# Rework of the final combine of routed expert rows (buffers, loads, weighing, stores), and a new place for the second chunk's transposes in the attention projections

A Trainium2 kernel in raw Bass, reviewed for correctness before it was run.

## The reference

~~~python
import numpy as np
import jax
import jax.numpy as jnp
def _softmax(x, axis=-1):
    return jax.nn.softmax(x, axis=axis)
def _gelu(x):
    return jax.nn.gelu(x, approximate=True)
def _silu(x):
    return jax.nn.silu(x)
def _sigmoid(x):
    return jax.nn.sigmoid(x)
def _layernorm(x, axis=-1, eps=1e-05):
    m = jnp.mean(x, axis=axis, keepdims=True)
    v = jnp.var(x, axis=axis, keepdims=True)
    return (x - m) / jnp.sqrt(v + eps)
def _scatter_add(tgt, idx, src, axis=0):
    return tgt.at[idx].add(src)
def _segment_sum(src, seg, n):
    return jax.ops.segment_sum(src, seg, n)
kernel_name = 'mk_seq_preln_d1_jaxref_r4_bfeaa9'
def setup_inputs(seed: int=0):
    np.random.seed(seed)
    _w = jnp.asarray
    def _L0_attn_setup():
        import jax, jax.numpy as jnp
        import numpy as np
        from jax import lax
        DIM = 256
        B, N = (4, 1024)
        def _rmsnorm(x, gamma):
            scale = jnp.asarray(x.shape[-1], x.dtype) ** 0.5
            norm = jnp.sqrt(jnp.sum(x * x, axis=-1, keepdims=True))
            return x / jnp.maximum(norm, 1e-12) * scale * gamma
        key = jax.random.key(seed)
        k1, k2 = jax.random.split(key)
        x = jax.random.normal(k1, (B, N, DIM), dtype=jnp.float32)
        w_qkva = jax.random.normal(k2, (3 * DIM, DIM), dtype=jnp.float32) * DIM ** (-0.5)
        gamma = jnp.ones((DIM,), dtype=jnp.float32)
        return {'x': x, 'w_qkva': w_qkva, 'gamma': gamma}
    _L0_attn_in = _L0_attn_setup()
    def _L0_ffn_setup():
        import jax, jax.numpy as jnp
        import numpy as np
        D_MODEL = 256
        HIDDEN = 1024
        NUM_ROUTED = 7
        TOP_K = 2
        def _swiglu(x_flat, wg, wu, wd):
            g = jnp.einsum('nd,edh->enh', x_flat, wg)
            u = jnp.einsum('nd,edh->enh', x_flat, wu)
            h = jax.nn.silu(g) * u
            return jnp.einsum('enh,ehd->end', h, wd)
        key = jax.random.key(seed)
        ks = jax.random.split(key, 8)
        s = 0.02
        return {'x': jax.random.normal(ks[0], (4, 512, D_MODEL), jnp.float32), 'router_w': jax.random.normal(ks[1], (NUM_ROUTED, D_MODEL), jnp.float32) * s, 'w_gate': jax.random.normal(ks[2], (NUM_ROUTED, D_MODEL, HIDDEN), jnp.float32) * s, 'w_up': jax.random.normal(ks[3], (NUM_ROUTED, D_MODEL, HIDDEN), jnp.float32) * s, 'w_down': jax.random.normal(ks[4], (NUM_ROUTED, HIDDEN, D_MODEL), jnp.float32) * s, 'sw_gate': jax.random.normal(ks[5], (1, D_MODEL, HIDDEN), jnp.float32) * s, 'sw_up': jax.random.normal(ks[6], (1, D_MODEL, HIDDEN), jnp.float32) * s, 'sw_down': jax.random.normal(ks[7], (1, HIDDEN, D_MODEL), jnp.float32) * s}
    _L0_ffn_in = _L0_ffn_setup()
    _d = {'L0_attn_x': _L0_attn_in['x'], 'L0_attn_w_qkva': _L0_attn_in['w_qkva'], 'L0_attn_gamma': _L0_attn_in['gamma'], 'L0_ffn_router_w': _L0_ffn_in['router_w'], 'L0_ffn_w_gate': _L0_ffn_in['w_gate'], 'L0_ffn_w_up': _L0_ffn_in['w_up'], 'L0_ffn_w_down': _L0_ffn_in['w_down'], 'L0_ffn_sw_gate': _L0_ffn_in['sw_gate'], 'L0_ffn_sw_up': _L0_ffn_in['sw_up'], 'L0_ffn_sw_down': _L0_ffn_in['sw_down']}
    _x0 = _d['L0_attn_x']
    _d['L0_attn_x'] = jax.random.normal(jax.random.fold_in(jax.random.key(seed), 1), (4, 1024, 256), dtype=_x0.dtype)
    del _x0
    return _d
def reference(L0_attn_x, L0_attn_w_qkva, L0_attn_gamma, L0_ffn_router_w, L0_ffn_w_gate, L0_ffn_w_up, L0_ffn_w_down, L0_ffn_sw_gate, L0_ffn_sw_up, L0_ffn_sw_down):
    def _L0_attn_ref(x, w_qkva, gamma):
        import jax, jax.numpy as jnp
        import numpy as np
        from jax import lax
        DIM = 256
        B, N = (4, 1024)
        def _rmsnorm(x, gamma):
            scale = jnp.asarray(x.shape[-1], x.dtype) ** 0.5
            norm = jnp.sqrt(jnp.sum(x * x, axis=-1, keepdims=True))
            return x / jnp.maximum(norm, 1e-12) * scale * gamma
        h = _rmsnorm(x, gamma)
        qkva = jnp.einsum('bnd,ed->bne', h, w_qkva)
        q, kv, a = jnp.split(qkva, 3, axis=-1)
        a = jax.nn.sigmoid(a)
        def binary_operator(e_i, e_j):
            a_i, kv_i = e_i
            a_j, kv_j = e_j
            return (a_j * a_i, a_j * kv_i + kv_j)
        _, y = lax.associative_scan(binary_operator, (a, kv), axis=1)
        return q * y
    def _L0_ffn_ref(x, router_w, w_gate, w_up, w_down, sw_gate, sw_up, sw_down):
        import jax, jax.numpy as jnp
        import numpy as np
        D_MODEL = 256
        HIDDEN = 1024
        NUM_ROUTED = 7
        TOP_K = 2
        def _swiglu(x_flat, wg, wu, wd):
            g = jnp.einsum('nd,edh->enh', x_flat, wg)
            u = jnp.einsum('nd,edh->enh', x_flat, wu)
            h = jax.nn.silu(g) * u
            return jnp.einsum('enh,ehd->end', h, wd)
        orig_shape = x.shape
        x_flat = x.reshape(-1, orig_shape[-1])
        N = x_flat.shape[0]
        logits = x_flat @ router_w.T
        top_vals, top_idx = jax.lax.top_k(logits, TOP_K)
        top_w = jax.nn.softmax(top_vals, axis=-1)
        combine = jnp.sum(jax.nn.one_hot(top_idx, NUM_ROUTED, dtype=x.dtype) * top_w[..., None], axis=1)
        routed_out = _swiglu(x_flat, w_gate, w_up, w_down)
        mixed = jnp.einsum('end,ne->nd', routed_out, combine)
        shared_out = _swiglu(x_flat, sw_gate, sw_up, sw_down)
        mixed = mixed + jnp.mean(shared_out, axis=0)
        return mixed.reshape(orig_shape)
    x = L0_attn_x
    x = x + _L0_attn_ref(_layernorm(x, axis=-1), L0_attn_w_qkva, L0_attn_gamma)
    x = x + _L0_ffn_ref(_layernorm(x, axis=-1), L0_ffn_router_w, L0_ffn_w_gate, L0_ffn_w_up, L0_ffn_w_down, L0_ffn_sw_gate, L0_ffn_sw_up, L0_ffn_sw_down)
    return x
_drawn_inputs = setup_inputs
def setup_inputs(seed=0):
    import zlib
    import numpy as np
    out = dict(_drawn_inputs(seed))
    spreads = {'L0_attn_gamma': (1.0, 0.2)}
    factors = {'L0_ffn_router_w': 4.691,
     'L0_ffn_w_gate': 3.991,
     'L0_ffn_w_up': 3.944,
     'L0_ffn_w_down': 3.948,
     'L0_ffn_sw_gate': 2.85,
     'L0_ffn_sw_up': 2.817,
     'L0_ffn_sw_down': 2.818}
    for name, (base, spread) in spreads.items():
        noise = np.random.default_rng([zlib.crc32(name.encode()), seed]).standard_normal(out[name].shape)
        drawn = base * np.exp(spread * noise) if base else spread * noise
        out[name] = jnp.asarray(drawn.astype(out[name].dtype))
    for name, factor in factors.items():
        out[name] = (out[name] * factor).astype(out[name].dtype)
    return out
~~~

## The kernel before

This version passed the check below.

Parts that the change does not touch are left out, as marked.

~~~python
from contextlib import ExitStack
import concourse.bass as bass
from concourse import mybir
F32 = mybir.dt.float32
F32R = mybir.dt.float32r
F16 = mybir.dt.float16
I32 = mybir.dt.int32
ALU = mybir.AluOpType
ACT = mybir.ActivationFunctionType
AX_X = mybir.AxisListType.X
P = 128
SLOT = 256
EPS = 1e-5
TINY2 = 1e-24
LOWEST = -3.0e38
def preln_scan_moe_kernel(nc, x, w_qkva, gamma, router_w, w_gate, w_up, w_down,
                          sw_gate, sw_up, sw_down, out):
    B, S, D = x.shape
    E, _, H = w_gate.shape
    N = B * S
    TILES = N // P
    CH = 512
    CT = CH // P
    NC = N // CH
    KD = D // P
    JH = H // P
    EP = 8
    TOP = 2
    ST = SLOT // P
    SHARED = N // SLOT
    SBN = 4
    SA = SHARED - SBN
    BLOCKS = (TOP * N + E * (P - 1)) // P
    NS = E - 1
    ROUTED = (BLOCKS - NS + 1) // 2
    QUAD = 2 * SLOT
    QUADS = 12
    PAIRED = ROUTED - 2 * QUADS
    TURNS = QUADS + PAIRED
    AT_PAIRS, FULL = QUADS * QUAD, ROUTED * SLOT
    THR = N // P
    COLS = NS + ROUTED * ST
    R0 = SA + NS
    LONES = list(range(SA, R0))
    assert SA == 12 and R0 % 2 == 0 and NS % 2 == 0 and TURNS % 2 == 0
    assert PAIRED == 8 and E <= PAIRED and COLS >= BLOCKS
    GT = 8
    OTHERS = [8, 8, 8, 0]
    FROM = [sum(OTHERS[:j]) for j in range(SBN + 1)]
    GOT = ST + max(OTHERS)
    T0 = SA * ST
    assert FROM[SBN] == T0
    WEIGHED = 4
    MIXED = [TOP * (ST + WEIGHED) + WEIGHED, TOP * (2 * ST + WEIGHED) + WEIGHED]
    MIXED += [MIXED[1] + OTHERS[1], MIXED[1] + OTHERS[1] + OTHERS[2]]
    assert OTHERS == 3 * [2 * WEIGHED] + [0]
    CHUNKS = TOP * TILES // GT
    PAIRS = JH // 2
    WPART = KD * H
    assert B == 4 and S == 2 * CH and KD == 2 and WPART == JH * D and SBN % 2 == 0 and E < EP
    x_t = x.rearrange("b (k p) d -> p (b k) d", p=P)
    out_t = out.rearrange("b (k p) d -> p (b k) d", p=P)
    z_dram = nc.dram_tensor("z_rows", [N, D], F32).ap()
    sorted_dram = nc.dram_tensor("sorted_rows", [COLS * P, D], F32).ap()
    y_dram = nc.dram_tensor("expert_rows", [TOP * N + COLS * P, D], F32).ap()
    BK = 32
    NBK = P // BK
    LD = 16 * NBK
    def piece_of(dram, n, size, a):
        v = dram.rearrange("(s b j) (a c) -> s a j b c", b=size // BK, j=BK, a=NBK)
        return v[bass.ds(n, 1), a].rearrange("s j b c -> (s j) b c")
    def rows_of(dram, slot):
        return dram.rearrange("(s t p) d -> s p t d", p=P, t=ST)[bass.ds(slot, 1)].rearrange(
            "a p t d -> p (a t) d")
    with ExitStack() as ctx:
# ... lines 76 to 131 left out
        over_to = sb("over_to", [P, 2], at=hT_at + 12 * KD * CH + 60 * EP)
        w_spare = [sb("w_spare0", [P, 3, WPART], at=w_at[1]), sb("w_spare1", [P, 3, WPART], at=w_at[1] + 12 * WPART)]
        w_lone = [w_spare[i % 2] for i in range(NS)]
        w_raw = [sb(f"w_raw{b}", [P, 3, WPART], at=w_at[b] + 12 * WPART) for b in range(2)]
        xs_lone = sb("xs_lone", [P, 2, KD, QUAD], at=xs_at)
        h_lone = sb("h_lone", [P, JH, SLOT], at=h_at)
        GROUPS = TOP * TILES // 16
        assert 16 * P <= 2048 and GROUPS * COLS <= 512 and 16 % GT == 0 and TILES % 16 == 0
        hot_lo = sb("hot_lo", [P, 2, GT, P], F16, at=w_at[1])
        hot_val = sb("hot_val", [P, 2, GT, COLS], F16, at=w_at[1] + 8 * GT * P)
        in_groups = sb("in_groups", [P, GROUPS, COLS], at=w_at[1] + 12 * GT * P)
        hot_hi = sb("hot_hi", [P, GT, COLS], at=w_at[1] + 24 * GT * P)
        pos_lo = sb("pos_lo", [P, TOP, TILES], at=w_at[1] + 24 * GT * P + 4 * GT * COLS)
        pos_hi = sb("pos_hi", [P, TOP, TILES], at=w_at[1] + 24 * GT * P + 4 * GT * COLS + 4 * TOP * TILES)
        rows_f = sb("rows_f", [P, 2, COLS], at=w_at[1] + 24 * GT * P + 4 * GT * COLS + 8 * TOP * TILES)
        assert 24 * GT * P + 4 * GT * COLS + 8 * TOP * TILES + 8 * COLS <= 4 * TILES * D and COLS <= P
        got = sb("got", [P, 2, GOT, TOP, D], at=w_at[1])
        ident = sb("ident", [P, P])
        below = sb("below", [P, P])
        ones = sb("ones", [P, P])
        count_i = sb("count_i", [P, P + 1], I32, at=w_at[0])
        count_f = sb("count_f", [P, P])
        lane = sb("lane", [P, 1])
        eps = sb("eps", [P, CT])
        power = sb("power", [P, CT])
        r_nat = sb("r_nat", [E, D])
        rT = sb("rT", [P, KD, EP])
        g_nat = sb("g_nat", [KD, P])
        gT = sb("gT", [P, KD])
# ... lines 161 to 174 left out
        DESC, NUMBERS = iota_f[:, 0:EP], iota_f[0:1, EP:EP + TURNS]
        GROUP_AT, VALUES = iota_f[:, 40:40 + GROUPS], iota_f[:, 48:64]
# ... lines 177 to 194 left out
        ps = ctx.enter_context(nc.psum_tensor("ps", [P, 8, 512], F32))
        def sem(name):
            return ctx.enter_context(nc.semaphore(name))
# ... lines 198 to 246 left out
        x_ld = [sem("x_ld0"), sem("x_ld1")]
        xT_psum = sem("xT_psum")
        xhi_ready = sem("xhi_ready")
        x_split = sem("x_split")
        whi_ready = [sem(f"whi_ready{k}") for k in range(3)]
        wlo_ready = [sem(f"wlo_ready{k}") for k in range(3)]
        gu_psum = sem("gu_psum")
        silu_ready = sem("silu_ready")
        gated = sem("gated")
        hhi_ready = sem("hhi_ready")
        h_ready = sem("h_ready")
        down_psum = sem("down_psum")
        down_free = sem("down_free")
        half_added = sem("half_added")
        y_half = sem("y_half")
        y_out = [sem("y_out0"), sem("y_out1")]
        got_in = [sem("got_in0"), sem("got_in1")]
        weighed = sem("weighed")
        summed = sem("summed")
        mixed = sem("mixed")
        outs = sem("outs")
        PARTS = (2, 1, 0)
        PART_BANKS = (0, 1, 6)
        WARM = (14, 4)
        NB0 = R0 + ROUTED
        def slot_of(i):
            return LONES[i] if i < NS else R0 + i - NS
        def lones_before(n):
            return sum(k < n for k in LONES)
        def blocks_of(i):
            return 1 if i < NS else ST
        def col_of(i):
            return i if i < NS else NS + (i - NS) * ST
        def signals(i):
            return 16 * sum(blocks_of(k) for k in range(i % 2, i + 1, 2))
# ... lines 282 to 287 left out
        block = ctx.enter_context(nc.Block())
        def raw_rows(gate, up, down):
            return (gate.rearrange("(p k) h -> p k h", p=P), up.rearrange("(p k) h -> p k h", p=P),
                    down.rearrange("(j p) d -> p j d", p=P))
# ... lines 292 to 296 left out
        def _(sp):
            for half in range(2):
                ts = slice(half * CT // 2, (half + 1) * CT // 2)
                sp.dma_start(resid[:, ts, :], x_t[:, ts, :]).then_inc(x_half[half], 16)
            w_v = w_qkva.rearrange("(e p) d -> p e d", p=P)
            for part in PARTS:
# ... lines 303 to 307 left out
            def load_x(n, slot, dram, par):
                sp.wait_ge(xT_psum, n + 1)
                for a in range(NBK):
                    sp.dma_start(x_rows[a * BK:(a + 1) * BK, par, :, :], piece_of(dram, slot, SLOT, a)
# ... lines 312 to 318 left out
            for g in range(NC - 1):
# ... lines 320 to 323 left out
                if g == NC - 2:
                    sp.wait_ge(q_psum, NC)
                for a in range(NBK):
                    sp.dma_start(z_in[g][a * BK:(a + 1) * BK, :, :], piece_of(z_dram, g, CH, a)
# ... lines 328 to 353 left out
            def load_sorted(i):
                n = slot_of(i)
                sp.wait_ge(xT_psum, n + 1)
                sp.wait_ge(x_put[i % 2], 16 * (i // 2 + 1))
                for a in range(NBK):
# ... lines 359 to 419 left out
                        put_and_load(i * 4 + (2 * u + 4 + par), par, i * 2 + (u + 2))
                    load_gate_up(i * 2 + (u + 2), u, i * 4 + (R0 + 2 * u + 2))
            for j in range(PAIRED):
                r, n, u = QUADS + j, R0 + 2 * QUADS + j, j % 2
                load_down(r + 1, 1 - u, n, shared_rows if r + 1 == TURNS else None)
                if r + 2 <= TURNS:
                    load_gate_up(r + 2, u, n + 1, shared_rows if r + 2 == TURNS else None)
                v = n + 4 - R0
                if v < ROUTED:
                    put_and_load(v, u, v // 2)
                else:
                    load_x(n + 4, SA + v - ROUTED, z_dram, u)
            def store_others(j):
                sp.dma_start(out_t[:, FROM[j]:FROM[j + 1], :], resid[:, FROM[j]:FROM[j + 1], :]).then_inc(outs, 16)
            def store_own(j):
                sp.wait_ge(down_free, j + (NB0 + 2))
                t0 = j * ST + T0
                sp.dma_start(out_t[:, t0:t0 + ST, :], resid[:, t0:t0 + ST, :]).then_inc(outs, 16)
            y_of = y_dram[0:TOP * N].rearrange("(k t p) d -> p k t d", k=TOP, p=P)
            def load_got(j):
                u = j % 2
                for k in range(TOP):
                    sp.dma_start(got[:, u, 0:ST, k, :], y_of[:, k, T0 + j * ST:T0 + (j + 1) * ST, :]
                                 ).then_inc(got_in[u], 16)
                    if OTHERS[j]:
                        sp.dma_start(got[:, u, ST:ST + OTHERS[j], k, :], y_of[:, k, FROM[j]:FROM[j + 1], :]
                                     ).then_inc(got_in[u], 16)
            for u in range(2):
                sp.wait_ge(y_out[u], signals(NS + ROUTED - 2 + u))
            for u in range(2):
                load_got(u)
            sp.wait_ge(mixed, MIXED[0])
            store_others(0)
            load_got(2)
            store_own(0)
            sp.wait_ge(mixed, MIXED[1])
            load_got(3)
            store_own(1)
            for j in (1, 2):
                sp.wait_ge(mixed, MIXED[j + 1])
                store_others(j)
            for j in (2, 3):
                store_own(j)
            sp.wait_ge(outs, 16 * (2 * SBN - 1))
        @block.gpsimd
        def _(pool):
            made = [0]
            def own(ins):
                made[0] += 1
                ins.then_inc(pool_step, 1)
            def step(ins):
                own(ins)
                pool.wait_ge(pool_step, made[0])
            own(pool.memset(ident[:, :], 0.0))
            own(pool.memset(below[:, :], 1.0))
            own(pool.memset(ones[:, :], 1.0))
# ... lines 476 to 493 left out
            def scales1(g):
                ts = slice(g * CT, (g + 1) * CT)
                pool.wait_ge(mv1_ready, g + 1)
                if g == 0:
                    pool.tensor_tensor(scale1[:, ts], var1[:, ts], power[:, :], ALU.pow).then_inc(scaled1, 1)
                    return
                inv_sqrt(scale1[:, ts], var1[:, ts])
# ... lines 501 to 539 left out
            def scatter_y(i):
# ... lines 541 to 544 left out
                for t in range(blocks_of(i)):
                    c = col_of(i) + t
                    pool.indirect_dma_start(
                        y_dram, bass.IndirectOffsetOnAxis(ap=idx_y[:, c:c + 1], axis=0),
                        y_rows[:, i % 2, t, :], None, bounds_check=TOP * N + COLS * P - 1).then_inc(y_out[i % 2], 16)
            pool.wait_ge(listed, 1)
            for i in range(4):
# ... lines 552 to 565 left out
            def gather_ahead(i):
                pool.wait_ge(xT_psum, slot_of(i) + 1)
                gather_x(i)
            for r in range(QUADS):
# ... lines 570 to 584 left out
        def _(act):
# ... lines 586 to 607 left out
            def x_hi(n, h):
                act.wait_ge(xT_psum, n + 3)
                act.activation(unit(xs_hi, h), ps[:, 6, :].rearrange("p (k n) -> p k n", k=KD),
                               ACT.Copy).then_inc(xhi_ready, 1)
# ... lines 612 to 617 left out
            def h_hi_part(g):
                act.wait_ge(hT_psum, g + 1)
                if g >= 2:
                    act.wait_ge(q_psum, g - 1)
                bank = 0 if g else 4
                act.activation(hT_hi[:, g % 2, :, :], ps[:, bank:bank + 2, :], ACT.Copy
# ... lines 624 to 662 left out
            def lone(i, between=()):
# ... lines 664 to 677 left out
                act.activation(y_rows[:, i % 2, 0, :], ps[:, 4, 0:D], ACT.Copy).then_inc(down_free, 1)
            def slot(n, h, r=None, nxt=None, turns=(), early=False, between=()):
                for p in range(PAIRS):
                    q = n * PAIRS + p
# ... lines 682 to 700 left out
                if r is not None:
                    act.wait_ge(down_psum, n + 2)
                    act.wait_ge(y_free, r)
                    act.activation(y_rows[:, h % 2, :, :], ps[:, 4:6, D:2 * D], ACT.Copy).then_inc(y_half, 1)
            def quad(n, h, r=None, nxt=None, turns=((2, 2), (5, 3)), early=False, between=()):
                for j in range(JH):
                    q = n * PAIRS + j
# ... lines 708 to 741 left out
            for i in range(2):
                lone(i)
            lone(2, between={p: lambda p=p: round_w((0, 0, 1, 1)[p], 0, loads_of(0, 0), p % 2) for p in range(4)})
            lone(3, between={p: lambda p=p: round_w(2, 0, loads_of(0, 0), p) for p in range(2)})
            for i in range(4, 6):
                lone(i)
            assert R0 % 4 == 2
            with act.Fori(0, QUADS // 2) as i:
                for u in range(2):
                    quad(i * 4 + (R0 + 2 * u), 2 - 2 * u, r=i * 4 + (NS + 1 + 2 * u),
                         nxt=(1 - u, i * 16 + loads_of(1 - u, u + 1)))
            P0 = R0 + 2 * QUADS
            with act.Fori(0, PAIRED // 4) as i:
                for u in range(4):
                    slot(i * 4 + (P0 + u), (P0 + u) % 4, r=i * 4 + (P0 + u - R0 + NS + 1), turns=((2, 2),),
                         nxt=(1 - u % 2, i * 32 + loads_of(1 - u % 2, QUADS + u + 1)))
            act.wait_ge(mix_ready, TOP)
            def weigh(j, ps_):
                act.wait_ge(got_in[j % 2], (64, 64, 128, 96)[j])
                for p in ps_:
                    t = FROM[j] + p - ST
                    for k in range(TOP):
                        act.activation(got[:, j % 2, p, k, :], got[:, j % 2, p, k, :], ACT.Identity,
                                       scale=mix_w[:, k, t:t + 1]).then_inc(weighed, 1)
            half = ST + WEIGHED
            quad(NB0, NB0 % 4, between={6: lambda: weigh(0, range(half, half + 2)),
                                        7: lambda: weigh(0, range(half + 2, half + WEIGHED))})
            weigh(1, range(ST, ST + OTHERS[1]))
            quad(NB0 + 2, (NB0 + 2) % 4, turns=(), between={
                j: lambda j=j: weigh(2, (ST + j,)) for j in range(OTHERS[2])})
        @block.tensor
        def _(pe):
            pe.wait_ge(consts, 5)
            for _ in range(WARM[0]):
                pe.transpose(ps[:, 3, 0:P], ident[:, :], ident[:, :])
            pe.wait_ge(small_in, 32)
            pe.transpose(ps[:, 7, 0:KD], g_nat[:, :], ident[0:KD, 0:KD])
            for k in range(KD):
                last = pe.transpose(ps[:, 7, KD + k * E:KD + k * E + E],
                                    r_nat[:, :].rearrange("e (p k) -> e k p", k=KD)[:, k],
                                    ident[0:E, 0:E])
            last.then_inc(prep, 1)
            def turn_w(part, bank):
                pe.wait_ge(w_in[part], 16)
                for k in range(KD):
                    for e in range(KD):
                        last = pe.transpose(ps[:, bank, k * D + e * P:k * D + (e + 1) * P],
                                            w_nat[:, part * KD + e, k * P:(k + 1) * P], ident[:, :])
                last.then_inc(prep, 1)
            def turn_first():
# ... lines 792 to 796 left out
                last.then_inc(hT_psum, 1)
            def turn_h(g):
                pe.wait_ge(h_ready1, g)
                pe.wait_ge(hT_split, g)
# ... lines 801 to 808 left out
            def turn_last_z():
# ... lines 810 to 814 left out
                        last = pe.transpose(ps[:, kd, k * P:(k + 1) * P], z[:, kd], ident[:, :])
                last.then_inc(zT_psum, 1)
            def route(g, bank):
                pe.wait_ge(zT_ready, g + 1)
                if g >= 1:
                    pe.wait_ge(lg_ready, g)
                for k in range(CT):
                    for kd in range(KD):
                        last = pe.matmul(ps[:, bank, k * EP:k * EP + E],
                                         zT[g][:, kd, k * P:(k + 1) * P], rT[:, kd, 0:E],
                                         start=kd == 0, stop=kd == KD - 1)
                last.then_inc(lg_psum, 1)
            def project(g, part, bank, signal, first=False):
                c = g % 2
                for e in range(KD):
                    at = e * P
                    terms = [(w, h, kd) for kd in range(KD)
                             for w, h in ((wT_hi, hT_hi), (wT_hi, hT_lo), (wT_lo, hT_hi))]
                    for i, (w, h, kd) in enumerate(terms):
                        if first and e == 0 and i == len(terms) // KD:
                            pe.wait_ge(hT_split, 1)
                        last = pe.matmul(ps[:, bank + e, :], w[:, part, kd, at:at + P], h[:, c, kd, :],
                                         start=i == 0, stop=i == len(terms) - 1)
                last.then_inc(signal, 1)
            def turn_back(g, bank):
                pe.wait_ge(o_ready, g + 1)
                if g >= 1:
                    pe.wait_ge(res_ready, g)
                for k in range(CT):
                    for e in range(KD):
                        at = (k % 2) * D + e * P
                        last = pe.transpose(ps[:, bank + k // 2, at:at + P],
                                            y_sb[:, g % 2, e, k * P:(k + 1) * P], ident[:, :])
                last.then_inc(o_psum, 1)
# ... lines 849 to 854 left out
            for g in range(NC):
                one = 2 + 2 * (g % 2)
                two = 6 - one
                if g == 0:
                    pe.wait_ge(hT_first_lo, 1)
                    pe.wait_ge(wT_split, 1)
                else:
                    pe.wait_ge(hT_split, g + 1)
                    pe.wait_ge(y_ready, g)
                project(g, 2, one, a_psum, first=g == 0)
                if g >= 1:
                    turn_back(g - 1, 6)
                if g >= 3:
                    route(g - 3, 0)
                if g >= 1:
                    pe.wait_ge(o_ready, g)
                if g == 0:
                    pe.wait_ge(wT_split, 2)
                project(g, 1, two, kv_psum)
                if g + 1 < NC:
                    turn_h(g + 1)
                pe.wait_ge(a_ready, g + 1)
                if g == 0:
                    pe.wait_ge(wT_split, 3)
                project(g, 0, one, q_psum)
            def last_back():
                turn_back(NC - 1, 4)
            def last_routes(g):
                pe.wait_ge(res_ready, NC - 1)
                route(g, 7)
            def ranks():
                pe.wait_ge(hot, 1)
                flat = tmp[:, :, :].rearrange("p t e -> p (t e)")
                pe.matmul(ps[:, 7, 0:TILES * EP], below[:, :], flat, start=True, stop=True)
                pe.matmul(ps[:, 7, TILES * EP:2 * TILES * EP], ones[:, :], flat, start=True, stop=True
                          ).then_inc(pre_psum, 1)
            def list_part(c):
# ... lines 892 to 897 left out
                last.then_inc(hot_used, 1)
            def slot(n, h, buf, m=None, between=(), down=None, skip=NS):
                pe.wait_ge(x_split, n - skip + 1)
                if m is not None:
# ... lines 902 to 933 left out
                last.then_inc(down_psum, 1)
            def down_wide(j, both, hi, tiles=range(ST)):
                for t in tiles:
                    pe.matmul(ps[:, 4 + t, :].rearrange("p (b d) -> p b d", d=D),
# ... lines 938 to 941 left out
                return last
            def quad(n, h, buf, m=None, between=(), skip=NS, ahead=2, wide=True):
                pe.wait_ge(x_split, n - skip + 2)
                if m is not None:
# ... lines 946 to 982 left out
            def lone(i):
                n = slot_of(i)
                x = unit(xs_lone, n % 4)
                w = w_lone[i]
                pe.wait_ge(xT_psum, n + 3)
                pe.wait_ge(lone_in[i], 32)
                for p in range(PAIRS):
# ... lines 990 to 1029 left out
        def _(dve):
# ... lines 1031 to 1040 left out
            step(dve.memset(keep[:, :, 0:1], 0.0))
            def collect(g, stats, signal):
                if g >= 1:
                    dve.wait_ge(signal, g)
                for k in range(CT):
                    if signal is mv1_taken and g == 0 and k % 2 == 0:
                        dve.wait_ge(x_half[k // 2], 16)
                    last = dve.bn_stats(stats[:, k, :], resid[:, g * CT + k, :])
                step(last)
            def settle(g, stats, mv, signal):
                for k in range(CT):
                    last = dve.bn_aggr(mv[:, g * CT + k, :], stats[:, k, :])
                last.then_inc(signal, 1)
                dve.wait_ge(signal, g + 1)
            def statistics(g, stats, mv, signal):
                collect(g, stats, signal)
                settle(g, stats, mv, signal)
# ... lines 1058 to 1070 left out
            def first_rows():
                dve.wait_ge(scaled1, 1)
                for t in range(CT):
                    dve.tensor_scalar(z_all[:, t, :], resid[:, t, :], mv1[:, t, 0:1], scale1[:, t:t + 1],
                                      ALU.subtract, ALU.mult).then_inc(h_first, 1)
            def first_lo(kd, rounded, signal):
                dve.wait_ge(rounded, 1)
                dve.tensor_tensor(hT_lo[:, 0, kd, :], ps[:, 4 + kd, :], hT_hi[:, 0, kd, :].bitcast(F32),
                                  ALU.subtract).then_inc(signal, 1)
            def h_lo_part(g):
                dve.wait_ge(hT_rounded, g + 1)
                bank = 0 if g else 4
                dve.tensor_tensor(hT_lo[:, g % 2, :, :], ps[:, bank:bank + 2, :],
                                  hT_hi[:, g % 2, :, :].bitcast(F32), ALU.subtract
                                  ).then_inc(hT_split, 1)
            def residual(g, bank=6, stats=True):
                dve.wait_ge(o_psum, g + 1)
                rows = resid[:, g * CT:(g + 1) * CT, :]
                back = ps[:, bank:bank + 2, :].rearrange("p b (k d) -> p (b k) d", d=D)
                dve.tensor_tensor(rows, back, rows, ALU.add).then_inc(res_ready, 1)
                if stats:
                    statistics2(g)
# ... lines 1093 to 1095 left out
            def turn_z(g):
# ... lines 1097 to 1102 left out
                last.then_inc(zT_ready, 1)
            def take_logits(g, bank):
                dve.wait_ge(lg_psum, g + 1)
                dve.tensor_copy(logits[:, g * CT:(g + 1) * CT, 0:E],
# ... lines 1107 to 1123 left out
            def times_q(g):
                c, q = g % 2, 2 + 2 * (g % 2)
                dve.wait_ge(q_psum, g + 1)
                dve.tensor_tensor(y_sb[:, c, :, :], ps[:, q:q + 2, :], y_sb[:, c, :, :], ALU.mult
                                  ).then_inc(o_ready, 1)
            def turn_x(h, nth):
                dve.wait_ge(x_ld[h % 2], nth)
                for k in range(KD):
                    half = ps[:, 6, k * SLOT:(k + 1) * SLOT]
                    last = dve.transpose(half.rearrange("p (b j) -> p b j", j=BK),
                                         x_rows[:, h % 2, :, :].rearrange("p b (i k) -> p k b i", k=KD)[:, k])
                last.then_inc(xT_psum, 1)
            def turn_lone(h, nth):
                dve.wait_ge(x_ld[h % 2], nth)
                for k in range(KD):
                    last = dve.transpose(unit(xs_lone, h)[:, k, 0:P].rearrange("p (b j) -> p b j", j=BK),
                                         x_rows[:, h % 2, 0:P // BK, :].rearrange("p b (i k) -> p k b i", k=KD)[:, k])
                last.then_inc(xT_psum, 1)
            def x_lo(nth, h):
                dve.wait_ge(xhi_ready, nth)
# ... lines 1144 to 1241 left out
            FAR = float(TOP * N * P)
# ... lines 1243 to 1304 left out
            AT_Q, AT_P = NS, NS + QUADS
# ... lines 1306 to 1360 left out
            def take_lists():
                step(dve.tensor_scalar(rows_f[:, 0, :], rows_f[:, 0, :], -1.0, None, ALU.add))
                step(dve.tensor_scalar(rows_f[:, 1, :], rows_f[:, 0, :], float(N), -float(N), ALU.is_ge, ALU.mult))
                step(dve.tensor_tensor(rows_f[:, 1, :], rows_f[:, 1, :], rows_f[:, 0, :], ALU.add))
                step(dve.tensor_scalar(rows_f[:, 1, :], rows_f[:, 1, :], 0.0, None, ALU.max))
                dve.tensor_copy(idx_x[:, :], rows_f[:, 1, :]).then_inc(listed, 1)
            def take_targets():
                dve.wait_ge(listed, 1)
                step(dve.tensor_scalar(rows_f[:, 1, :], count_f[:, 0:COLS], float(P), float(TOP * N + 1),
                                       ALU.mult, ALU.add))
                step(dve.tensor_tensor(rows_f[:, 1, :], rows_f[:, 1, :], lane[:, 0:1].broadcast_to([P, COLS]),
                                       ALU.add))
                step(dve.scalar_tensor_tensor(out=rows_f[:, 1, :], in0=rows_f[:, 0, :], scalar=0.0,
                                              in1=rows_f[:, 1, :], op0=ALU.is_lt, op1=ALU.mult))
                step(dve.tensor_tensor(rows_f[:, 0, :], rows_f[:, 0, :], rows_f[:, 1, :], ALU.add))
                dve.tensor_copy(idx_y[:, :], rows_f[:, 0, :]).then_inc(listed, 1)
            mixes = [0]
            def mix(j, ps_):
                u = j % 2
                dve.wait_ge(got_in[u], (64, 64, 128, 96)[j])
                first_of = mixes[0]
                for k in range(TOP):
                    for i, p in enumerate(ps_):
                        if k:
                            dve.wait_ge(mixed, first_of + i + 1)
                        t = T0 + j * ST + p if p < ST else FROM[j] + p - ST
                        row = resid[:, t:t + 1, :]
                        mixes[0] += 1
                        dve.scalar_tensor_tensor(out=row, in0=got[:, u, p, k:k + 1, :],
                                                 scalar=mix_w[:, k, t:t + 1], in1=row,
                                                 op0=ALU.mult, op1=ALU.add).then_inc(mixed, 1)
            def split_up(m, buf):
                dve.wait_ge(whi_ready[1], m + 1)
                for half in range(2):
                    split_half(m, buf, half)
            def split_half(m, buf, half):
                cols = slice(half * WPART // 2, (half + 1) * WPART // 2)
                if half == 0:
                    dve.wait_ge(whi_ready[1], m + 1)
                ins = dve.tensor_tensor(w_lo[buf][:, 1, cols], w_raw[buf][:, 1, cols],
                                        w_hi[buf][:, 1, cols].bitcast(F32), ALU.subtract)
                if half:
                    ins.then_inc(wlo_ready[1], 1)
            def loads(n):
                return LD * (n // 2 + 1)
            added = [0]
            def add_wide(n, tile):
                rows = resid[:, tile:tile + ST, :]
                dve.wait_ge(down_psum, n + 2)
                if tile >= T0:
                    dve.wait_ge(mixed, mixes[0])
                added[0] += 1
                dve.tensor_tensor(rows, ps[:, 4:6, 0:D], rows, ALU.add).then_inc(half_added, 1)
                dve.wait_ge(half_added, added[0])
                dve.tensor_tensor(rows, ps[:, 4:6, D:2 * D], rows, ALU.add).then_inc(down_free, 1)
                dve.wait_ge(down_free, n + 2)
            def add_narrow(n, tile):
                rows = resid[:, tile:tile + ST, :]
                dve.wait_ge(down_psum, n + 2)
                if tile >= T0:
                    dve.wait_ge(mixed, mixes[0])
                dve.tensor_tensor(rows, ps[:, 6, :].rearrange("p (t d) -> p t d", d=D), rows, ALU.add
                                  ).then_inc(down_free, 1)
                dve.wait_ge(down_free, n + 2)
            def gate(n, at, par, early, skip, up):
                q = n * PAIRS + at
                hq = (n - skip) * PAIRS + at
                dve.wait_ge(silu_ready, q + 1)
                dve.wait_ge(h_ready, hq + (1 if early else 2))
                dve.tensor_tensor(h32_of(par, early), up, silu[:, par, :, :], ALU.mult).then_inc(gated, 1)
            def rest(n, at, par, early, skip, out, hi):
# ... lines 1432 to 1434 left out
            def turn(n, h, ahead, nth, skip, kind):
                if kind == "lone":
                    turn_lone((h + ahead) % 4, nth)
                else:
                    dve.wait_ge(x_split, n + ahead - skip)
                    dve.wait_ge(down_free, n + 1)
                    turn_x((h + ahead) % 4, nth)
            def slot(n, h, turns=(), nxt=None, routed=None, shared=None, early=False, between=(), skip=NS):
                for p in range(PAIRS):
                    par = p % 2
# ... lines 1445 to 1462 left out
                if routed is not None:
                    dve.wait_ge(y_half, routed)
                    dve.tensor_tensor(y_rows[:, h % 2, :, :], ps[:, 4:6, 0:D], y_rows[:, h % 2, :, :], ALU.add
                                      ).then_inc(down_free, 1)
            def quad(n, h, turns=(), kind="pair", nxt=None, routed=None, shared=None, early=False, between=(), skip=NS):
                for j in range(JH):
                    par = j % 2
# ... lines 1470 to 1553 left out
            for i in range(3):
                lone(i)
            lone(3, between={2: lambda: split_half(1, 0, 0), 3: lambda: split_half(1, 0, 1)})
            for i in range(4, 6):
                lone(i)
            with dve.Fori(0, QUADS // 2) as i:
                for u in range(2):
                    nth = i * (2 * LD) + loads(R0 + 2 * u + 2)
                    quad(i * 4 + (R0 + 2 * u), 2 - 2 * u, turns=((1, 2, nth), (4, 3, nth)),
                         nxt=(i * 2 + (u + 2), 1 - u), routed=i * 4 + (2 * u + 1))
            P0 = R0 + 2 * QUADS
            with dve.Fori(0, PAIRED // 4) as i:
                for u in range(4):
                    slot(i * 4 + (P0 + u), (P0 + u) % 4, turns=((1, 2, i * (2 * LD) + loads(P0 + u + 2)),),
                         nxt=(i * 4 + (QUADS + u + 2), 1 - u % 2), routed=i * 4 + (2 * QUADS + u + 1))
            dve.wait_ge(mix_ready, TOP)
            def rows_of_weighed(j, p0):
                t = FROM[j] + p0 - ST
                return resid[:, t:t + WEIGHED, :], got[:, j % 2, p0:p0 + WEIGHED, 0, :], got[:, j % 2, p0:p0 + WEIGHED, 1, :]
            def sum_weighed(j, p0, nth):
                rows, a, b = rows_of_weighed(j, p0)
                dve.wait_ge(weighed, TOP * WEIGHED * nth)
                dve.tensor_tensor(a, a, b, ALU.add).then_inc(summed, 1)
            def add_weighed(j, p0, nth):
                rows, a, b = rows_of_weighed(j, p0)
                dve.wait_ge(summed, nth)
                mixes[0] += WEIGHED
                dve.tensor_tensor(rows, rows, a, ALU.add).then_inc(mixed, WEIGHED)
            half = ST + WEIGHED
            quad(NB0, NB0 % 4, turns=ahead_of(NB0), shared=SA, between={
                6: lambda: mix(0, (0,)), 7: lambda: mix(0, (1,)),
                "down": lambda: (mix(0, range(ST, half)), sum_weighed(0, half, 1), add_weighed(0, half, 1)),
                "half": lambda: mix(1, (0, 1))})
            quad(NB0 + 2, (NB0 + 2) % 4, shared=SA + 2, between={
                0: lambda: sum_weighed(1, ST, 2), 1: lambda: add_weighed(1, ST, 2),
                2: lambda: sum_weighed(1, half, 3), 3: lambda: add_weighed(1, half, 3),
                5: lambda: sum_weighed(2, ST, 4), 6: lambda: add_weighed(2, ST, 4),
                "down": lambda: (sum_weighed(2, half, 5), add_weighed(2, half, 5), mix(2, (0, 1))),
                "half": lambda: mix(3, (0, 1))})
_INS = ['L0_attn_x', 'L0_attn_w_qkva', 'L0_attn_gamma', 'L0_ffn_router_w', 'L0_ffn_w_gate',
        'L0_ffn_w_up', 'L0_ffn_w_down', 'L0_ffn_sw_gate', 'L0_ffn_sw_up', 'L0_ffn_sw_down']
def kernel(**inputs):
    import numpy as _np
    import concourse.bacc as _bacc
    from concourse import mybir as _mybir
    from concourse.bass_utils import run_bass_kernel_spmd as _run
    nc = _bacc.Bacc("TRN2", target_bir_lowering=False, num_devices=1)
    arrays, args = {}, []
    for name in _INS:
        a = _np.ascontiguousarray(inputs[name])
        arrays[f"in_{name}_dram"] = a
        args.append(nc.dram_tensor(f"in_{name}_dram", a.shape, _mybir.dt.from_np(a.dtype), kind="ExternalInput").ap())
    shape = inputs['L0_attn_x'].shape
    args.append(nc.dram_tensor("out_0_dram", shape, _mybir.dt.float32, kind="ExternalOutput").ap())
# ... lines 1608 to 1611 left out
~~~

## The change

The two small rotating `got` buffers become one area that holds the routed rows of all 24 early tiles, loaded in six batches of four with a semaphore each. The last eight tiles get two small buffers, `own_got`, over the row-load and expert-output buffers once those are idle. ScalarE can then weigh tiles without waiting for slots to be released, and finished tiles are stored in smaller groups. On TensorE, the transposes for attention chunk 1 move into the middle of chunk 0's q projection, so that half of that projection runs before chunk 1's rows are needed.

~~~diff
--- before.py
+++ after.py
@@ -44,17 +44,14 @@
     LONES = list(range(SA, R0))
     assert SA == 12 and R0 % 2 == 0 and NS % 2 == 0 and TURNS % 2 == 0
     assert PAIRED == 8 and E <= PAIRED and COLS >= BLOCKS
     GT = 8
-    OTHERS = [8, 8, 8, 0]
-    FROM = [sum(OTHERS[:j]) for j in range(SBN + 1)]
-    GOT = ST + max(OTHERS)
     T0 = SA * ST
-    assert FROM[SBN] == T0
-    WEIGHED = 4
-    MIXED = [TOP * (ST + WEIGHED) + WEIGHED, TOP * (2 * ST + WEIGHED) + WEIGHED]
-    MIXED += [MIXED[1] + OTHERS[1], MIXED[1] + OTHERS[1] + OTHERS[2]]
-    assert OTHERS == 3 * [2 * WEIGHED] + [0]
+    BATCH = 4
+    BATCHES = T0 // BATCH
+    OWN = TOP * ST
+    MIXED = [2 * OWN + BATCH * (b + 1) for b in range(5)] + [4 * OWN + BATCH * 6]
+    assert BATCHES == 6 and SBN == 4
     CHUNKS = TOP * TILES // GT
     PAIRS = JH // 2
     WPART = KD * H
     assert B == 4 and S == 2 * CH and KD == 2 and WPART == JH * D and SBN % 2 == 0 and E < EP
@@ -144,9 +141,11 @@
         pos_lo = sb("pos_lo", [P, TOP, TILES], at=w_at[1] + 24 * GT * P + 4 * GT * COLS)
         pos_hi = sb("pos_hi", [P, TOP, TILES], at=w_at[1] + 24 * GT * P + 4 * GT * COLS + 4 * TOP * TILES)
         rows_f = sb("rows_f", [P, 2, COLS], at=w_at[1] + 24 * GT * P + 4 * GT * COLS + 8 * TOP * TILES)
         assert 24 * GT * P + 4 * GT * COLS + 8 * TOP * TILES + 8 * COLS <= 4 * TILES * D and COLS <= P
-        got = sb("got", [P, 2, GOT, TOP, D], at=w_at[1])
+        got = sb("got", [P, T0, TOP, D], at=w_at[1])
+        own_got = [sb("own_got0", [P, ST, TOP, D], at=rows_at), sb("own_got1", [P, ST, TOP, D], at=y_at)]
+        assert 4 * T0 * TOP * D <= 24 * WPART
         ident = sb("ident", [P, P])
         below = sb("below", [P, P])
         ones = sb("ones", [P, P])
         count_i = sb("count_i", [P, P + 1], I32, at=w_at[0])
@@ -259,9 +258,10 @@
         down_free = sem("down_free")
         half_added = sem("half_added")
         y_half = sem("y_half")
         y_out = [sem("y_out0"), sem("y_out1")]
-        got_in = [sem("got_in0"), sem("got_in1")]
+        got_in = [sem(f"got_in{b}") for b in range(BATCHES)]
+        own_in = [sem(f"own_in{j}") for j in range(SBN)]
         weighed = sem("weighed")
         summed = sem("summed")
         mixed = sem("mixed")
         outs = sem("outs")
@@ -428,40 +428,47 @@
                 if v < ROUTED:
                     put_and_load(v, u, v // 2)
                 else:
                     load_x(n + 4, SA + v - ROUTED, z_dram, u)
-            def store_others(j):
-                sp.dma_start(out_t[:, FROM[j]:FROM[j + 1], :], resid[:, FROM[j]:FROM[j + 1], :]).then_inc(outs, 16)
+            def store_tiles(t0, t1):
+                sp.dma_start(out_t[:, t0:t1, :], resid[:, t0:t1, :]).then_inc(outs, 16)
             def store_own(j):
                 sp.wait_ge(down_free, j + (NB0 + 2))
-                t0 = j * ST + T0
-                sp.dma_start(out_t[:, t0:t0 + ST, :], resid[:, t0:t0 + ST, :]).then_inc(outs, 16)
+                store_tiles(T0 + j * ST, T0 + (j + 1) * ST)
             y_of = y_dram[0:TOP * N].rearrange("(k t p) d -> p k t d", k=TOP, p=P)
-            def load_got(j):
-                u = j % 2
+            def load_got(b):
+                ts = slice(b * BATCH, (b + 1) * BATCH)
                 for k in range(TOP):
-                    sp.dma_start(got[:, u, 0:ST, k, :], y_of[:, k, T0 + j * ST:T0 + (j + 1) * ST, :]
-                                 ).then_inc(got_in[u], 16)
-                    if OTHERS[j]:
-                        sp.dma_start(got[:, u, ST:ST + OTHERS[j], k, :], y_of[:, k, FROM[j]:FROM[j + 1], :]
-                                     ).then_inc(got_in[u], 16)
+                    sp.dma_start(got[:, ts, k, :], y_of[:, k, ts, :]).then_inc(got_in[b], 16)
+            def load_own(j):
+                for k in range(TOP):
+                    sp.dma_start(own_got[j % 2][:, :, k, :], y_of[:, k, T0 + j * ST:T0 + (j + 1) * ST, :]
+                                 ).then_inc(own_in[j], 16)
             for u in range(2):
                 sp.wait_ge(y_out[u], signals(NS + ROUTED - 2 + u))
-            for u in range(2):
-                load_got(u)
-            sp.wait_ge(mixed, MIXED[0])
-            store_others(0)
-            load_got(2)
-            store_own(0)
+            load_got(0)
+            sp.wait_ge(xT_psum, NB0 + SBN + 2)
+            load_own(0)
+            load_got(1)
+            load_own(1)
+            for b in range(2, BATCHES):
+                load_got(b)
+            for j in range(2, SBN):
+                sp.wait_ge(mixed, TOP * ST * (j - 1))
+                load_own(j)
             sp.wait_ge(mixed, MIXED[1])
-            load_got(3)
-            store_own(1)
-            for j in (1, 2):
-                sp.wait_ge(mixed, MIXED[j + 1])
-                store_others(j)
-            for j in (2, 3):
+            store_tiles(0, 2 * BATCH)
+            for j in range(2):
                 store_own(j)
-            sp.wait_ge(outs, 16 * (2 * SBN - 1))
+            sp.wait_ge(mixed, MIXED[3])
+            store_tiles(2 * BATCH, 4 * BATCH)
+            sp.wait_ge(mixed, MIXED[4])
+            store_tiles(4 * BATCH, 5 * BATCH)
+            store_own(2)
+            sp.wait_ge(mixed, MIXED[5])
+            store_tiles(5 * BATCH, 6 * BATCH)
+            store_own(3)
+            sp.wait_ge(outs, 16 * 8)
         @block.gpsimd
         def _(pool):
             made = [0]
             def own(ins):
@@ -755,21 +762,18 @@
                 for u in range(4):
                     slot(i * 4 + (P0 + u), (P0 + u) % 4, r=i * 4 + (P0 + u - R0 + NS + 1), turns=((2, 2),),
                          nxt=(1 - u % 2, i * 32 + loads_of(1 - u % 2, QUADS + u + 1)))
             act.wait_ge(mix_ready, TOP)
-            def weigh(j, ps_):
-                act.wait_ge(got_in[j % 2], (64, 64, 128, 96)[j])
-                for p in ps_:
-                    t = FROM[j] + p - ST
+            def weigh(tiles):
+                for t in tiles:
+                    act.wait_ge(got_in[t // BATCH], 16 * TOP)
                     for k in range(TOP):
-                        act.activation(got[:, j % 2, p, k, :], got[:, j % 2, p, k, :], ACT.Identity,
+                        act.activation(got[:, t, k, :], got[:, t, k, :], ACT.Identity,
                                        scale=mix_w[:, k, t:t + 1]).then_inc(weighed, 1)
-            half = ST + WEIGHED
-            quad(NB0, NB0 % 4, between={6: lambda: weigh(0, range(half, half + 2)),
-                                        7: lambda: weigh(0, range(half + 2, half + WEIGHED))})
-            weigh(1, range(ST, ST + OTHERS[1]))
-            quad(NB0 + 2, (NB0 + 2) % 4, turns=(), between={
-                j: lambda j=j: weigh(2, (ST + j,)) for j in range(OTHERS[2])})
+            quad(NB0, NB0 % 4, between={j: lambda j=j: weigh((j - 4,)) for j in range(4, JH)})
+            weigh(range(4, 13))
+            quad(NB0 + 2, (NB0 + 2) % 4, turns=(), between={j: lambda j=j: weigh((13 + j,)) for j in range(JH - 1)})
+            weigh(range(20, T0))
         @block.tensor
         def _(pe):
             pe.wait_ge(consts, 5)
             for _ in range(WARM[0]):
@@ -823,11 +827,13 @@
                         last = pe.matmul(ps[:, bank, k * EP:k * EP + E],
                                          zT[g][:, kd, k * P:(k + 1) * P], rT[:, kd, 0:E],
                                          start=kd == 0, stop=kd == KD - 1)
                 last.then_inc(lg_psum, 1)
-            def project(g, part, bank, signal, first=False):
+            def project(g, part, bank, signal, first=False, between=None):
                 c = g % 2
                 for e in range(KD):
+                    if e and between is not None:
+                        between()
                     at = e * P
                     terms = [(w, h, kd) for kd in range(KD)
                              for w, h in ((wT_hi, hT_hi), (wT_hi, hT_lo), (wT_lo, hT_hi))]
                     for i, (w, h, kd) in enumerate(terms):
@@ -870,14 +876,14 @@
                     pe.wait_ge(o_ready, g)
                 if g == 0:
                     pe.wait_ge(wT_split, 2)
                 project(g, 1, two, kv_psum)
-                if g + 1 < NC:
+                if 1 <= g < NC - 1:
                     turn_h(g + 1)
                 pe.wait_ge(a_ready, g + 1)
                 if g == 0:
                     pe.wait_ge(wT_split, 3)
-                project(g, 0, one, q_psum)
+                project(g, 0, one, q_psum, between=(lambda: turn_h(1)) if g == 0 else None)
             def last_back():
                 turn_back(NC - 1, 4)
             def last_routes(g):
                 pe.wait_ge(res_ready, NC - 1)
@@ -1374,20 +1380,19 @@
                                               in1=rows_f[:, 1, :], op0=ALU.is_lt, op1=ALU.mult))
                 step(dve.tensor_tensor(rows_f[:, 0, :], rows_f[:, 0, :], rows_f[:, 1, :], ALU.add))
                 dve.tensor_copy(idx_y[:, :], rows_f[:, 0, :]).then_inc(listed, 1)
             mixes = [0]
-            def mix(j, ps_):
-                u = j % 2
-                dve.wait_ge(got_in[u], (64, 64, 128, 96)[j])
+            def mix_own(j, ps_):
+                dve.wait_ge(own_in[j], 16 * TOP)
                 first_of = mixes[0]
                 for k in range(TOP):
                     for i, p in enumerate(ps_):
                         if k:
                             dve.wait_ge(mixed, first_of + i + 1)
-                        t = T0 + j * ST + p if p < ST else FROM[j] + p - ST
+                        t = T0 + j * ST + p
                         row = resid[:, t:t + 1, :]
                         mixes[0] += 1
-                        dve.scalar_tensor_tensor(out=row, in0=got[:, u, p, k:k + 1, :],
+                        dve.scalar_tensor_tensor(out=row, in0=own_got[j % 2][:, p, k:k + 1, :],
                                                  scalar=mix_w[:, k, t:t + 1], in1=row,
                                                  op0=ALU.mult, op1=ALU.add).then_inc(mixed, 1)
             def split_up(m, buf):
                 dve.wait_ge(whi_ready[1], m + 1)
@@ -1566,31 +1571,28 @@
                 for u in range(4):
                     slot(i * 4 + (P0 + u), (P0 + u) % 4, turns=((1, 2, i * (2 * LD) + loads(P0 + u + 2)),),
                          nxt=(i * 4 + (QUADS + u + 2), 1 - u % 2), routed=i * 4 + (2 * QUADS + u + 1))
             dve.wait_ge(mix_ready, TOP)
-            def rows_of_weighed(j, p0):
-                t = FROM[j] + p0 - ST
-                return resid[:, t:t + WEIGHED, :], got[:, j % 2, p0:p0 + WEIGHED, 0, :], got[:, j % 2, p0:p0 + WEIGHED, 1, :]
-            def sum_weighed(j, p0, nth):
-                rows, a, b = rows_of_weighed(j, p0)
-                dve.wait_ge(weighed, TOP * WEIGHED * nth)
-                dve.tensor_tensor(a, a, b, ALU.add).then_inc(summed, 1)
-            def add_weighed(j, p0, nth):
-                rows, a, b = rows_of_weighed(j, p0)
-                dve.wait_ge(summed, nth)
-                mixes[0] += WEIGHED
-                dve.tensor_tensor(rows, rows, a, ALU.add).then_inc(mixed, WEIGHED)
-            half = ST + WEIGHED
+            def sum_weighed(b):
+                ts = slice(b * BATCH, (b + 1) * BATCH)
+                dve.wait_ge(weighed, TOP * BATCH * (b + 1))
+                dve.tensor_tensor(got[:, ts, 0, :], got[:, ts, 0, :], got[:, ts, 1, :], ALU.add).then_inc(summed, 1)
+            def add_weighed(b):
+                ts = slice(b * BATCH, (b + 1) * BATCH)
+                dve.wait_ge(summed, b + 1)
+                mixes[0] += BATCH
+                dve.tensor_tensor(resid[:, ts, :], resid[:, ts, :], got[:, ts, 0, :], ALU.add).then_inc(mixed, BATCH)
+            def mix_weighed(b):
+                sum_weighed(b)
+                add_weighed(b)
             quad(NB0, NB0 % 4, turns=ahead_of(NB0), shared=SA, between={
-                6: lambda: mix(0, (0,)), 7: lambda: mix(0, (1,)),
-                "down": lambda: (mix(0, range(ST, half)), sum_weighed(0, half, 1), add_weighed(0, half, 1)),
-                "half": lambda: mix(1, (0, 1))})
+                6: lambda: mix_own(0, (0,)), 7: lambda: mix_own(0, (1,)),
+                "down": lambda: (mix_own(1, (0, 1)), mix_weighed(0)), "half": lambda: mix_weighed(1)})
             quad(NB0 + 2, (NB0 + 2) % 4, shared=SA + 2, between={
-                0: lambda: sum_weighed(1, ST, 2), 1: lambda: add_weighed(1, ST, 2),
-                2: lambda: sum_weighed(1, half, 3), 3: lambda: add_weighed(1, half, 3),
-                5: lambda: sum_weighed(2, ST, 4), 6: lambda: add_weighed(2, ST, 4),
-                "down": lambda: (sum_weighed(2, half, 5), add_weighed(2, half, 5), mix(2, (0, 1))),
-                "half": lambda: mix(3, (0, 1))})
+                0: lambda: sum_weighed(2), 1: lambda: add_weighed(2),
+                3: lambda: sum_weighed(3), 4: lambda: add_weighed(3),
+                7: lambda: sum_weighed(4),
+                "down": lambda: (add_weighed(4), mix_own(2, (0, 1)), mix_own(3, (0, 1))), "half": lambda: mix_weighed(5)})
 _INS = ['L0_attn_x', 'L0_attn_w_qkva', 'L0_attn_gamma', 'L0_ffn_router_w', 'L0_ffn_w_gate',
         'L0_ffn_w_up', 'L0_ffn_w_down', 'L0_ffn_sw_gate', 'L0_ffn_sw_up', 'L0_ffn_sw_down']
 def kernel(**inputs):
     import numpy as _np
~~~

## The check

The check is the build for the chip, then a run in the instruction-level simulator with its race detector on. The run must end, and the outputs must be finite and agree with the reference within bounds. The ways it can end:

A. it passes
B. a data race: two accesses to the same memory (SBUF, PSUM or DRAM) that nothing orders, a PSUM bank conflict among them
C. a semaphore race: a wait that different increments can meet, or an increment or clear that is not ordered with a wait and can change what the wait sees
D. deadlock or hang: instructions wait on each other for ever, whether the build finds the cycle, the simulator stops, or the run times out
E. NaN or inf turns up in an output or on the way
F. wrong values: finite, but they differ from the reference by more than the check allows
G. a read of memory that was never written or still holds another tile's data, or an access out of bounds
H. the build refuses the kernel: no space, an operand or instruction that the hardware rules do not allow, or a check of the builder such as low-precision accumulation
I. the chip stops the program with an error

## The review, before the run

Constants: NS=6, R0=18, ROUTED=32, NB0=50, T0=24, ST=2, TOP=2, BATCH=4, MIXED=[12,16,20,24,28,40].

**`got` over weight buffer 1.** It takes 24·2·256·4 = 49152 bytes, exactly 24·WPART. It therefore now also covers the last 8 KiB, the `down` part of `w_raw[1]`.
- Turn 19 is the last user of buffer 1. The shared turn 20 goes to buffer 0: `load_down(r + 1, 1 - u, ...)` with r=19, u=1. `if r + 2 <= TURNS` stops any later load.
- Both `y_out` waits precede `load_got(0)`. The last scatter follows the last routed down matmul, so the TensorE reads are over.

**`own_got0` over the row buffer.** `sp.wait_ge(xT_psum, NB0 + SBN + 2)` asks for 56. `x_hi` and `lone` both wait `n + 3` for slot n, so the last slot, 53, gives 56. The count is reachable and means every row read is done. The second shared quad has no turns. The size is 4096 bytes, equal to `x_rows`; that `rows_at` is its address is inferred from hidden lines.

**`own_got1` over `y_rows`.** All scatters are complete by the `y_out` waits. The last two quads pass no `r` or `routed`, so nothing writes `y_rows` again.

**Reuse of `own_got`.** `load_own(2)` waits `mixed` 4, which is own 0's four increments. `load_own(3)` waits 8, after own 1. Each `own_in[j]` and `got_in[b]` receives two DMAs and is waited at its full 32.

**`mixed`, all from VectorE in order.**
- Own 0 gives 4, own 1 gives 8, batches 0 and 1 give 12 and 16, batches 2 to 4 give 20, 24 and 28. Own 2 and 3 give 32 and 36, and batch 5 gives 40.
- The stores wait 16 for tiles 0–7, 24 for 8–15, 28 for 16–19 and 40 for 20–23. All match.
- The k=1 waits use `first_of + i + 1`, correct for each call. `add_wide` and `add_narrow` wait the running `mixes[0]`, so own rows are ordered with the shared adds.
- Eight stores match `outs` 16·8.

**`weighed` and `summed`.** ScalarE covers tiles 0–3, 4–12, 13–19 and 20–23: 48 increments in tile order. Batch b waits 8(b+1). `sum_weighed(3)` at j=3 needs tile 15 (ScalarE j=2), and `sum_weighed(4)` at j=7 needs tile 19 (j=6). `summed` reaches b+1 before each add.

**Cycles in the tail.**
- ScalarE stops at j=4 of quad NB0 for `got_in[0]`. That load is issued before the `xT_psum` wait, so it needs only `y_out`.
- VectorE needs `own_in[0]` at j=6; in the usual pattern its last row transposes come at j=4.
- The remaining `got` loads have no `mixed` wait before them, so ScalarE never depends on VectorE's mixing.
- `mix_weighed(1)` at "half" needs ScalarE's work after the quad. ScalarE's quad has no `r` tail waiting on VectorE.

**Moved `turn_h(1)`.** It writes banks 0–1 (the bank `h_hi_part(1)` reads), while q accumulates in banks 2–3. It sits between the e=0 and e=1 groups, so no accumulation group is open. Its old position already had `wT_split` 2; it now has 3. Chunks 2 to 7 keep their place.

Least trust belongs here: `hT_psum` 2 now comes after `a_ready` 1 and `wT_split` 3. If ScalarE ran `h_hi_part(1)` ahead of the sigmoid of chunk 0, or either engine left the last weight split until after chunk 1, this would deadlock. That order is in omitted lines. The a projection is finished well before the transposes and the weights are consumed 2, 1, 0, so the safe order is the natural one.

**Shapes and numerics.** The operands of the DMA loads are [128,4,256] and [128,2,256] on both sides. The arithmetic is the same weighted sum with a different grouping; every row read from `y_dram` has been scattered.

Chances: A 88, B 3, C 1, D 4, E 0.5, F 1.5, G 0.5, H 1, I 0.5.

Forecast: A

## The result

The version passed the check.

## An earlier try

An earlier version of this change deadlocked:

~~~text
DeadlockException: Deadlock detected!
simulate(): machine quiescent with 52 timeline(s) still parked — deadlock:
  core 0 I-1036: parked on SemWait { wait: SyncWait { sync_type: semaphore, id: 221, ant_name: Some("mixed"), wait_mode: sem_ge_imm, wait_value: Some(28), wait_reg: None }, receive_overhead_ns: 0 }
  core 0 I-2901: parked on SemWait { wait: SyncWait { sync_type: semaphore, id: 200, ant_name: Some("gated"), wait_mode: sem_ge_imm, wait_value: Some(218), wait_reg: None }, receive_overhead_ns: 8 }
  core 0 I-2903: parked on DeviceAcquire { device: Engine { engine: Activation, component: WAIT_STAGE }, role: OTHER, parts: DeviceParts { mask: 65535, mode: 0 } }
  core 0 I-2904: parked on DeviceAcquire { device: Engine { engine: Activation, component: WAIT_STAGE }, role: OTHER, parts: DeviceParts { mask: 65535, mode: 0 } }
  core 0 I-2906: parked on DeviceAcquire { device: Engine { engine: Activation, component: WAIT_STAGE }, role: OTHER, parts: DeviceParts { mask: 65535, mode: 0 } }
  core 0 I-2907: parked on DeviceAcquire { device: Engine { engine: Activation, component: WAIT_STAGE }, role: OTHER, parts: DeviceParts { mask: 65535, mode: 0 } }
[cut]
~~~

From that version to this one:

~~~diff
--- before.py
+++ after.py
@@ -764,20 +764,20 @@
                          nxt=(1 - u % 2, i * 32 + loads_of(1 - u % 2, QUADS + u + 1)))
             act.wait_ge(mix_ready, TOP)
             def weigh(tiles):
                 for t in tiles:
                     act.wait_ge(got_in[t // BATCH], 16 * TOP)
                     for k in range(TOP):
                         act.activation(got[:, t, k, :], got[:, t, k, :], ACT.Identity,
                                        scale=mix_w[:, k, t:t + 1]).then_inc(weighed, 1)
             quad(NB0, NB0 % 4, between={j: lambda j=j: weigh((j - 4,)) for j in range(4, JH)})
-            weigh(range(4, 12))
-            quad(NB0 + 2, (NB0 + 2) % 4, turns=(), between={j: lambda j=j: weigh((12 + j,)) for j in range(JH)})
+            weigh(range(4, 13))
+            quad(NB0 + 2, (NB0 + 2) % 4, turns=(), between={j: lambda j=j: weigh((13 + j,)) for j in range(JH - 1)})
             weigh(range(20, T0))
         @block.tensor
         def _(pe):
             pe.wait_ge(consts, 5)
             for _ in range(WARM[0]):
                 pe.transpose(ps[:, 3, 0:P], ident[:, :], ident[:, :])
             pe.wait_ge(small_in, 32)
             pe.transpose(ps[:, 7, 0:KD], g_nat[:, :], ident[0:KD, 0:KD])
             for k in range(KD):
@@ -1584,20 +1584,20 @@
             def mix_weighed(b):
                 sum_weighed(b)
                 add_weighed(b)
             quad(NB0, NB0 % 4, turns=ahead_of(NB0), shared=SA, between={
                 6: lambda: mix_own(0, (0,)), 7: lambda: mix_own(0, (1,)),
                 "down": lambda: (mix_own(1, (0, 1)), mix_weighed(0)), "half": lambda: mix_weighed(1)})
             quad(NB0 + 2, (NB0 + 2) % 4, shared=SA + 2, between={
                 0: lambda: sum_weighed(2), 1: lambda: add_weighed(2),
                 3: lambda: sum_weighed(3), 4: lambda: add_weighed(3),
-                6: lambda: sum_weighed(4), 7: lambda: add_weighed(4),
-                "down": lambda: (mix_own(2, (0, 1)), mix_own(3, (0, 1))), "half": lambda: mix_weighed(5)})
+                7: lambda: sum_weighed(4),
+                "down": lambda: (add_weighed(4), mix_own(2, (0, 1)), mix_own(3, (0, 1))), "half": lambda: mix_weighed(5)})
 _INS = ['L0_attn_x', 'L0_attn_w_qkva', 'L0_attn_gamma', 'L0_ffn_router_w', 'L0_ffn_w_gate',
         'L0_ffn_w_up', 'L0_ffn_w_down', 'L0_ffn_sw_gate', 'L0_ffn_sw_up', 'L0_ffn_sw_down']
 def kernel(**inputs):
     import numpy as _np
     import concourse.bacc as _bacc
     from concourse import mybir as _mybir
     from concourse.bass_utils import run_bass_kernel_spmd as _run
     nc = _bacc.Bacc("TRN2", target_bir_lowering=False, num_devices=1)
     arrays, args = {}, []
~~~

## Why

The decisive place is the handshake between ScalarE and VectorE in the last shared quad, because the earlier try deadlocked there.

**The earlier deadlock.**
- ScalarE weighed tile `12 + j` in step j, so tiles 18 and 19 came in steps 6 and 7.
- VectorE called `sum_weighed(4)` at step 6. Its wait, `TOP * BATCH * (b + 1)`, is 40 for b=4, so it needs every tile up to 19.
- In ScalarE's order the `gated` wait (parked at 218) stands before the weighing of tile 19. In VectorE's order the wait for 40 stands before the gates of its remaining steps.
- ScalarE therefore waited for a gate that VectorE would only issue after the sum, and VectorE waited for a tile that ScalarE would only weigh after that gate. ScalarE's later instructions are parked behind it in `WAIT_STAGE`.

The wait on `mixed` for 28 fits. It is `MIXED[4]` on the sync queue, behind the wait for `MIXED[3]` = 24. So batch 3 had been added and batch 4 had not.

**Why this version gets through.** ScalarE weighs tiles 4–12 before the quad and `13 + j` in steps 0–6, so tile 19 falls in step 6. VectorE calls `sum_weighed(4)` at step 7, and `add_weighed(4)` moved to "down". ScalarE is now one step ahead of the sums of batches 3 and 4 inside the quad: tile 15 at step 2 for the sum at step 3, and tile 19 at step 6 for the sum at step 7. These are the only printed differences from the deadlocked version.

In the earlier try tile 15 was weighed at step 3 for the sum at step 3, and that batch completed. An equal step number was therefore enough there. Whether either half of the repair would do alone is not run.

**Reuse of `own_got`.** `load_own(2)` and `load_own(3)` wait for `mixed` 4 and 8. Only VectorE increments `mixed`, first four times for own 0, then four for own 1. If `mix_weighed(0)` stood before `mix_own(1, (0, 1))`, the count would reach 8 with `own_got[1]` unread, and the load could overwrite it (not run).

**Stores.** VectorE's order gives 4, 8, 12, 16, 20, 24, 28, 32, 36, 40, which meets `MIXED` = [12, 16, 20, 24, 28, 40]. Batch 5 comes after own 2 and own 3, which is why the last entry is `4 * OWN + BATCH * 6`. A wait for 32, the plain continuation, would be met after own 2, before batch 5 was added (not run).

**Memory under the new buffers.** `got` fills 49152 bytes, exactly `24 * WPART`. Its loads follow both `y_out` waits. `own_got[0]` also waits for `xT_psum` 56, the last row transpose. `own_got[1]` lies at `y_at`, which the last two quads do not write, since they pass no `r`, `routed` or `early`.

**The moved transposes.** `turn_h(1)` stands between q's two output groups, so no accumulation is interrupted. The pass shows that no cycle arises with ScalarE.

**Not settled.** The deadlock log is cut before any line that can be read as VectorE's. The bodies of `quad` are left out, so the exact spot of each `between` call relative to the gate is inferred. The 218 cannot be counted out to a step. The `gated` line names no engine; that it is ScalarE's is read from the Activation lines after it.

## On a chip

The pass covers one simulated run and nothing from a chip is shown. The PSUM page says that overlapping engine accesses to one bank and quadrant raise an error rather than stall, so a chip run depends on the semaphore order in this code holding at real speeds.

## The review in hindsight

The forecast was right. The step that decided it was "`sum_weighed(3)` at j=3 needs tile 15 (ScalarE j=2), and `sum_weighed(4)` at j=7 needs tile 19 (j=6)". The second pair, sum at step 7 and tile at step 6, was sum at step 6 and tile at step 7 in the deadlocked version.

There is a real flaw next to it: "so ScalarE never depends on VectorE's mixing". It looked only at the loads. VectorE runs in order, so a `weighed` wait inside its quad also holds back its later `gate` calls, which increment `gated`. The earlier try's log shows a wait on `gated` parked, followed by Activation instructions stuck in `WAIT_STAGE`. The printed `.then_inc(gated, 1)` in `gate`, together with `sum_weighed` in the `between` table, showed the risk.

The review also placed least trust in `turn_h(1)`. No run shown failed there; the known deadlock was in the tail. The step comparison should have been argued as a cycle check rather than as a count.

## What to carry to other kernels

When two in-order engines hand work to each other in the steps of one loop, adding a second handshake inside those steps can close a cycle even if every count is reachable. For each wait, find the instruction with which the other engine produces the last increment, and make sure that neither that instruction nor anything before it on that engine needs something the waiter issues after the wait. Here a producer at step 7 for a consumer at step 6 deadlocked, and a producer at step 6 for a consumer at step 7 passed.
